# A change to a kernel

A Trainium2 kernel in raw Bass. Each change is traced through the code before it is run; then its result is given, and at the end why.

## The inputs

From the reference program:

~~~python
kernel_name = 'mk_xattn_ffn_d2_seqx_r8_412e62'
~~~

The reference program's inputs, by name, type and shape:

~~~text
x: float32 [8, 128, 256]
ctx_2048: float32 [8, 128, 256]
L0_xattn_encoding: float32 [2, 1, 1, 256, 8]
L0_xattn_Wq: float32 [128, 128]
L0_xattn_bq: float32 [128]
L0_xattn_Wk: float32 [128, 128]
L0_xattn_bk: float32 [128]
L0_xattn_Wv: float32 [128, 128]
L0_xattn_bv: float32 [128]
L0_xattn_Wm: float32 [128, 128]
L0_xattn_bm: float32 [128]
L0_ffn_router_weight: float32 [16, 256]
L0_ffn_e_bias: float32 [16]
L0_ffn_w_up: float32 [16, 256, 128]
L0_ffn_w_down: float32 [16, 128, 256]
L0_ffn_shared_up: float32 [256, 512]
L0_ffn_shared_down: float32 [512, 256]
L1_xattn_Wq: float32 [256, 256]
L1_xattn_Wk: float32 [256, 256]
L1_xattn_Wv: float32 [256, 256]
L1_ffn_W: float32 [256, 256]
L1_ffn_bias: float32 [256]
L1_ffn_rw1: float32 [64, 256]
L1_ffn_rb1: float32 [64]
L1_ffn_rw2: float32 [32, 64]
L1_ffn_rb2: float32 [32]
L1_ffn_A: float32 [16, 16, 256]
L1_ffn_B: float32 [16, 256, 16]
L1_ffn_gates: float32 [16]
~~~

## The kernel

This version passes the check below. Parts that the changes do not touch are left out, as marked.

~~~python
import math
from contextlib import ExitStack
import numpy as np
import concourse.bass as bass
from concourse import mybir
F32 = mybir.dt.float32
BF16 = mybir.dt.bfloat16
I32 = mybir.dt.int32
ALU = mybir.AluOpType
ACT = mybir.ActivationFunctionType
AX_X = mybir.AxisListType.X
P = 128
NB = 8
# ... lines 14 to 53 left out
def build(nc, t, out):
    with ExitStack() as ctx:
# ... lines 56 to 59 left out
        psum = ctx.enter_context(nc.psum_tensor("psum", [P, 8, 512], F32))
# ... lines 61 to 106 left out
        before = sb("before", [P, P], BF16)
        ones16 = sb("ones16", [P, P], BF16)
        page_no = sb("page_no", [P, TILES, NE])
        earlier = sb("earlier", [P, 4, 4])
# ... lines 111 to 156 left out
        misc_full = sem("misc_full")
        misc_free = sem("misc_free")
        st_full = sem("st_full")
        exp_done = sem("exp_done")
        pv_done = sem("pv_done")
# ... lines 162 to 164 left out
        v_taken = sem("v_taken")
# ... lines 166 to 206 left out
        scattered = sem("scattered")
        tile_in = [sem(f"tile_in{i}") for i in range(IN_DEPTH)]
        cT_full = sem("cT_full")
        cT_free = sem("cT_free")
        k_full = sem("k_full")
        k_squared = sem("k_squared")
        k_scaled = sem("k_scaled")
        kT_full = sem("kT_full")
        k_hi = sem("k_hi")
        k_rest = sem("k_rest")
        k_mid = sem("k_mid")
        k_lo = sem("k_lo")
        k_out = [sem(f"k_out{i}") for i in range(2)]
        t_full = sem("t_full")
        t_done = sem("t_done")
        u_full = sem("u_full")
        w_done = sem("w_done")
        r_done = sem("r_done")
        s_done = sem("s_done")
        d_full = sem("d_full")
        y_out = sem("y_out")
        y_stored = [sem(f"y_stored{i}") for i in range(OUT_DEPTH)]
        gathered = [sem(f"gathered{i}") for i in range(NB)]
        xt_full = sem("xt_full")
        xt_free = sem("xt_free")
        wm_full = sem("wm_full")
        lg_full = sem("lg_full")
        lg_taken = sem("lg_taken")
        hot_ready = sem("hot_ready")
        rank_full = sem("rank_full")
        k_raw = sem("k_raw")
        slots_ready = sem("slots_ready")
        dve_step = sem("dve_step")
        pool_step = sem("pool_step")
        def misc(u):
            return psum[:, 4 + (u % 3 if u < A_END else u % 2), :]
        def exp_buf(k):
            return psum[:, 2 * (k % 2):2 * (k % 2) + 2, :]
        def pv_bank(i):
            return psum[:, 6 + i, :]
        def ffn_x(b):
            return (qstk if b < NB // 2 else kstk)[2][:].rearrange("p k n -> p (k n)").bitcast(F32)[
                :, (b % 4) * D:(b % 4 + 1) * D]
        def f32_of(stack):
            return stack[:].rearrange("p k n -> p (k n)").bitcast(F32)
        def tile_x(n):
            k = n % IN_DEPTH
            return prob[k // 2][:, (k % 2) * 2 * D:(k % 2 + 1) * 2 * D]
        def tile_xT(n):
            return xnT[:].rearrange("p f n -> p (f n)")[:, (n % 4) * 2 * D:(n % 4 + 1) * 2 * D]
        def tile_y(n):
            k = n % OUT_DEPTH
            return f32_of((kstk[0], qstk[1])[k // 2])[:, (k % 2) * 2 * D:(k % 2 + 1) * 2 * D]
        def tile_w(n, t_):
            at = 2 * (n % 2) + t_
            return f32_of(qstk[0])[:, at * D:(at + 1) * D]
        def k_parts(p):
            home = (kstk[1][:].rearrange("p k n -> p (k n)"), wa[:].rearrange("p w c -> p (w c)").bitcast(BF16),
                    qstk[2][:].rearrange("p k n -> p (k n)"), kstk[2][:].rearrange("p k n -> p (k n)"))[p]
            return home[:, 0:6 * D].rearrange("p (t q n) -> p t q n", t=2, q=3)
        def k_flat(p):
            return (qkn[:].rearrange("p t n -> p (t n)"), rope_ab[:, 1].rearrange("p t n -> p (t n)"), pvT[:],
                    rope[:].rearrange("p t n -> p (t n)"))[p]
        def k_squares(p):
            return prob[1 + p // 2][:, (p % 2) * 2 * D:(p % 2 + 1) * 2 * D]
        def gather_buf(b, k):
            return wup[:].rearrange("p f e i -> p (f e i)")[:, (2 * b + k) * D:(2 * b + k + 1) * D]
        def tiles_of(n):
            return range(2 * n, min(2 * n + 2, TILES))
        def pair_rows(dram, n):
            return dram[2 * n * P:min(2 * n + 2, TILES) * P, :].rearrange("(t p) d -> p t d", p=P)
        def used(buf, n):
            return buf[:, 0:len(tiles_of(n)) * D]
        def times_of(r, n, depth):
            return len([m for m in range(n) if m % depth == r])
        def owners_on(engine):
            return nc.values_load_multi_w_load_instructions(
                owner_i[0:1, 0:TILES], engines=[engine], min_val=0, max_val=NE - 1, bass_reorder=False,
                skip_runtime_bounds_check_because="counted from zero and clamped to the last expert on chip")[1]
        MAXES = {0: [[(1, 0), (1, 1)], [(1, 2), (1, 3)], [(1, 4)], [(1, 5)], [(1, 6)], [(1, 7)], [(2, 0)], [(2, 1)]],
# ... lines 287 to 294 stand in the diff
            u += [("q", b + 3)] if b + 3 < NB and spot == 1 else []
            u += [("k", b + 3)] if b + 3 < NB and spot == 5 else []
            u += [("v+wm", b)] if spot == 9 else []
            return u
        def banks_of(use):
            return 2 if use[0] == "max" else 1
        def count(uses, steps, flags, b):
            return sum(len(uses(spot, *flags(b))) for spot in range(2 * steps))
        PROLOGUE = ([("cb", 0), ("k", 0), ("q", 0), ("v", 0), ("k", 1), ("q", 1)]
                    + [("max", 0, n) for n in range(4)] + [("k", 2), ("max", 0, 4), ("q", 2)]
                    + [("max", 0, 5), ("maxT", 0, 0), ("max", 0, 6), ("max", 0, 7)])
        FIRST = 2
        PRO_AT, N_PRO = {}, 0
        for use_ in PROLOGUE:
            PRO_AT[use_] = N_PRO
            N_PRO += banks_of(use_)
        A_AT, A_END = {}, N_PRO
        for b_ in range(NB):
            for spot_ in range(2 * PAIRS):
                for use_ in a_uses(b_, spot_):
                    A_AT[use_] = A_END
                    A_END += banks_of(use_)
        def first_use(start, uses, steps, flags, b):
            if isinstance(b, int):
                return start + sum(count(uses, steps, flags, x) for x in range(b))
            per = count(uses, steps, flags, 1)
            return start + count(uses, steps, flags, 0) - per + per * b
        CHUNK = NCH // 4
        FFN_IN = 16 * (2 * 4 + 2)
        B_EARLY = 6
        N_SHARED = NCH - NE
        B_END = A_END
        C_PRO = [("v", 0), ("xT", 0), ("q", 0), ("xT", 1), ("qT", 0), ("q", 1), ("xT", 2), ("qT", 1), ("q", 2)]
        C_STEPS = 4
        AHEAD = {"v": 1, "o": -1, "xT": 3, "q": 3, "qT": 2}
        D_EARLY = {(5, 6): ("dxT", 0), (5, 7): ("dxT", 1), (6, 1): ("dxT", 2), (6, 2): ("dxT", 3),
                   (6, 6): ("dh", 0), (7, 3): ("dlg", 0)}
        def c_uses(spot, o, m, t, pqk, late):
            u = [("v",)] if m and spot == 0 else []
            u += [("qT",)] if t and spot == 3 else []
            u += [("o",)] if o and spot == 4 else []
            u += [("xT",)] if pqk and spot == 5 else []
            u += [("q",)] if pqk and spot == 7 else []
            u += [D_EARLY[late, spot]] if (late, spot) in D_EARLY else []
            return u
        def c_flags(b):
            return b > 0, b < NB - 1, b < NB - 2, b < NB - 3, b * (b > 4)
        def c_index(flags, use):
            return [x for spot in range(2 * C_STEPS) for x in c_uses(spot, *flags)].index(use)
        C_FIRST = B_END + len(C_PRO)
        def c_base(b):
            return first_use(C_FIRST, c_uses, C_STEPS, c_flags, b)
        C_END = c_base(NB)
        D_USES = [("o",), ("dxT", 4), ("dxT", 5), ("dxT", 6), ("dxT", 7), ("dh", 1), ("dlg", 1)]
        def d_index(use):
            return C_END + D_USES.index(use)
        def xt_bank(b):
            return psum[:, 4 + b % 2, :]
        wm_bank, lg_bank, rank_bank = psum[:, 6, 0:D], psum[:, 7, 0:NB * NE], psum[:, 6, 0:P + NE]
        def y_banks(y):
            return psum[:, 2:4, :] if y % 2 == 0 else psum[:, 6:8, :]
        def stack_rows(par, ten, half):
            return scr[par, ten].rearrange("(k r) n -> r k n", r=P)[:, 4 * half:4 * half + 4, :]
        def parts_count(b):
            return 96 * (b // SETS + 1) + 16 * (b % SETS == 0)
        def ones_of(eng, par):
            halves = vt[par][:].rearrange("m a (g t j) r -> m (a g) t j r", g=2, t=2)
            eng.memset(halves[:, :, 0, :, 24:25], 1.0)
            eng.memset(halves[:, :, 1, :, 17:18], 1.0).then_inc(pv_free, 1)
        def add_factors(eng):
            eng.tensor_tensor(qk[:], rope_ab[:, 0], rope_ab[:, 1], ALU.add).then_inc(qk_ready, 1)
        def take_rest(eng, par):
            eng.tensor_tensor(qk_rest[:], qk[:], parts[par][:, :, 0, :], ALU.subtract).then_inc(rest_done, 1)
        def take_third(eng, par, tens=slice(0, 2)):
            eng.tensor_tensor(parts[par][:, tens, 2, :], qk_rest[:, tens, :], parts[par][:, tens, 1, :], ALU.subtract
                              ).then_inc(lo_done, 1)
        block = ctx.enter_context(nc.Block())
        @block.sync
        def _(sp):
            def by_channel(par, ten, first, n):
# ... lines 375 to 423 left out
            def max_rows(b, half, ready):
                sp.wait_ge(misc_free, ready)
                sp.dma_start(qstk[b % SETS][MAX_ROW:MAX_ROW + 41:8, 4 * half:4 * half + 4, :],
                             mT[:, half, :]).then_inc(mrow_in[half], 16)
            def rows_at(b, half):
                max_rows(b, half, A_AT["maxT", b, half] + 1)
# ... lines 430 to 517 left out
        def _(pe):
# ... lines 519 to 524 left out
            def values(b, bank):
                for mb in range(2):
                    last = nc.tensor.matmul(bank[:, mb * P:(mb + 1) * P], ctx_all[:, b, mb * P:(mb + 1) * P],
                                            wa[:, 4, :], start=True, stop=True)
                return last
            def max_scores(par, pair, banks):
                for nb in range(2):
                    for s in range(2):
                        rows = slice(ROWS * s, ROWS * s + ROWS)
                        last = nc.tensor.matmul(banks[s][:, nb * D:(nb + 1) * D],
                                                qstk[par][rows, pair, nb * P:(nb + 1) * P], kstk[par][rows, pair, :],
                                                start=True, stop=True)
                last.then_inc(misc_full, 2)
            def max_transpose(half, bank):
                o = bank.bitcast(BF16)
                for nb in range(2):
                    last = nc.tensor.transpose(o[0:24, nb * P:(nb + 1) * P],
                                               mpart[:, half, nb, :], eye16[:])
                last.then_inc(misc_full, 1)
            def scores(b, k, first=False):
                if not first:
                    pe.wait_ge(exp_done, b * PAIRS + k)
                if k % 4 == 0:
                    pe.wait_ge(mrow_in[k // 4], 16 * (b + 1))
                for mb in range(2):
                    for s in range(2):
                        rows = slice(ROWS * s, ROWS * s + ROWS)
                        last = nc.tensor.matmul(exp_buf(k)[:, s, mb * D:(mb + 1) * D],
                                                kstk[b % SETS][rows, k, mb * P:(mb + 1) * P],
                                                qstk[b % SETS][rows, k, :], start=True, stop=True)
                last.then_inc(st_full, 1)
            def pv(b, t):
                pe.wait_ge(exp_done, b * PAIRS + 2 * t + 3)
                if t == 0:
                    pe.wait_ge(pv_free, b + 2)
                    pe.wait_ge(v_taken, b)
                g, low = t // 2, t % 2 == 0
                for mb in range(2):
                    for j in range(4):
                        k, s = 2 * t + j // 2, j % 2
                        last = nc.tensor.matmul(
                            pv_bank(1)[32 * j:32 * j + 32, g * D:(g + 1) * D],
                            vt[b % 2][:, mb, 4 * t + j, 8:40] if low else vt[b % 2][:, mb, 4 * t + j, 0:32],
                            prob[(b * PAIRS + k) % 3][:, (2 * s + mb) * D:(2 * s + mb + 1) * D],
                            start=(low and mb == 0), stop=(not low and mb == 1), skip_group_check=True)
                last.then_inc(pv_done, 1)
            def turn_x(b):
                pe.wait_ge(xn_ready, NB + b + 1)
                if b < 2:
                    pe.wait_ge(misc_free, A_END)
                else:
                    pe.wait_ge(xt_free, b - 1)
                for f in range(2):
                    last = nc.tensor.transpose(xt_bank(b)[:, f * P:(f + 1) * P], ffn_x(b)[:, f * P:(f + 1) * P], eye[:])
                last.then_inc(xt_full, 1)
            def output(bank):
                return nc.tensor.matmul(bank, wa[:, 5, :], o3[:], start=True, stop=True)
            pe.wait_ge(w_in, 32)
            nc.tensor.matmul(misc(0)[:, 0:1], wa[:, 5, :], cols[:, 4:5], start=True, stop=True).then_inc(misc_full, 1)
            for use in PROLOGUE[1:]:
                kind, b = use[0:2]
                u = PRO_AT[use]
                if u + banks_of(use) > 3:
                    pe.wait_ge(misc_free, u - 3 + banks_of(use))
                if kind == "q":
                    pe.wait_ge(xn_ready, b + 1)
                    project(b, 0, misc(u))
                elif kind == "k":
                    pe.wait_ge(ctx_in[b], 16)
                    project(b, 2, misc(u))
                elif kind == "v":
                    values(0, misc(u)).then_inc(misc_full, 1)
                elif kind == "maxT":
                    pe.wait_ge(eye_in, 32)
                    pe.wait_ge(neg_done, 1)
                    max_transpose(0, misc(u))
                else:
                    if use[2] % 4 == 0:
                        pe.wait_ge(stack_in[0][use[2] // 4], 32)
                    max_scores(0, use[2], (misc(u), misc(u + 1)))
            scores(0, 0, first=True)
# ... lines 606 to 611 stand in the diff
                    max_scores(b % SETS, use[2], (bank, misc(u + 1)))
                elif kind == "q":
                    pe.wait_ge(xn_ready, b + 1)
                    project(b, 0, bank)
                elif kind == "k":
                    pe.wait_ge(ctx_rest, 16)
                    project(b, 2, bank)
                elif kind == "maxT":
                    pe.wait_ge(neg_done, 2 * b + use[2] + 1)
                    max_transpose(use[2], bank)
                else:
                    if b + 1 < NB:
                        last = values(b + 1, bank[:, 0:D])
                    if b:
                        pe.wait_ge(o3_ready, b)
                        last = output(bank[:, D:2 * D])
                    last.then_inc(misc_full, 1)
            for b in range(NB):
                for spot in range(2 * PAIRS):
                    step = spot // 2
                    if spot % 4 == 3:
                        pv(b, step // 2)
                    elif spot % 2:
                        pass
                    elif step < PAIRS - 1:
                        scores(b, step + 1)
                    elif b + 1 < NB:
                        scores(b + 1, 0)
                    for use in a_uses(b, spot):
                        a_use(use, misc(A_AT[use]), A_AT[use])
                    if b == NB - 1 and spot in (12, 14):
                        turn_x(spot // 2 - 6)
            def transposes(blocks, bank):
                for n, blk in enumerate(blocks):
                    last = nc.tensor.transpose(bank[:, n * P:(n + 1) * P], blk, eye[:])
                last.then_inc(misc_full, 1)
            def up(c, g):
                n = c * N_SHARED + g
                if n >= 2:
                    pe.wait_ge(relu_done, n - 1)
                else:
                    pe.wait_ge(k_raw, n + 1)
                pe.wait_ge(xt_free, 4 * c + 4)
                for f in range(2):
                    last = nc.tensor.matmul(psum[:, n % 2, :], wup[:, f, NE + g, :],
                                            xnT[:, f, c * HALF:(c + 1) * HALF], start=(f == 0), stop=(f == 1))
                last.then_inc(h_full, 1)
            def down(c, g):
                n = c * N_SHARED + g
                pe.wait_ge(a_done, n + 1)
                if n == 0:
                    pe.wait_ge(k_raw, CTX_PAIRS)
                if n == N_SHARED:
                    pe.wait_ge(lg_taken, 1)
                    pe.wait_ge(slots_ready, 1)
                for j in range(4):
                    last = nc.tensor.matmul(y_banks(c)[:, j // 2, (j % 2) * D:(j % 2 + 1) * D],
                                            act2[n % 2][:, j * P:(j + 1) * P], wdn[:, NE + g, :],
                                            start=(g == 0 and j % 2 == 0), stop=(g == N_SHARED - 1),
                                            skip_group_check=True)
                if g == N_SHARED - 1:
                    last.then_inc(y_full, 1)
            def logits(b):
                pe.wait_ge(xt_free, b + 1)
                if b == 0:
                    pe.wait_ge(pv_free, NB + 2)
                for f in range(2):
                    last = nc.tensor.matmul(lg_bank[:, b * NE:(b + 1) * NE], xnT[:, f, b * P:(b + 1) * P], wr[:, f, :],
                                            start=(f == 0), stop=(f == 1))
                last.then_inc(lg_full, 1)
            def rank():
                pe.wait_ge(const_ready, 2)
                pe.wait_ge(hot_ready, 1)
                h16 = hot16[:].rearrange("p b e -> p (b e)")
                nc.tensor.matmul(rank_bank[:, 0:P], before[:], h16, start=True, stop=False, skip_group_check=True)
                for s in range(1, NB):
                    nc.tensor.matmul(rank_bank[:, s * NE:P], ones16[:], h16[:, 0:P - s * NE], start=False,
                                     stop=(s == NB - 1), skip_group_check=True)
                for b in range(NB):
                    last = nc.tensor.matmul(rank_bank[:, P:P + NE], ones16[:], hot16[:, b, :], start=(b == 0),
# ... lines 692 to 761 left out
            def c_use(kind, b, par, bank, u):
# ... lines 763 to 765 left out
                elif kind == "q":
                    pe.wait_ge(misc_free, u)
# ... lines 768 to 851 left out
            for n, (kind, b) in enumerate(C_PRO):
                u = B_END + n
                if n >= 2:
                    pe.wait_ge(misc_free, u - 1)
                c_use(kind, b, b % 2, misc(u), u)
# ... lines 857 to 861 left out
            def slot_c(b0, i, shape):
                b = b0 + 2 * i
                o, m, t2, pqk, late = flags = c_flags(shape)
                n = 0
                for spot in range(2 * C_STEPS):
                    step = spot // 2
                    if spot % 2:
# ... lines 869 to 875 left out
                    for kind, *what in c_uses(spot, *flags):
                        u = c_base(b) + n
                        if kind in ("dxT", "dh", "dlg"):
                            pe.wait_ge(misc_free, u - 1 if kind == "dxT" else u)
                            d_use(kind, what[0], misc(u))
                            n += 1
                            continue
                        pe.wait_ge(misc_free, u - 1)
                        c_use(kind, b + AHEAD[kind], (b0 + AHEAD[kind]) % 2, misc(c_base(b0) + n), u)
# ... lines 885 to 890 left out
            def ring(use):
                u = d_index(use)
                if use[0] == "o":
                    pe.wait_ge(misc_free, u - 1)
                    c_use("o", NB - 1, 1, misc(u), u)
                else:
                    pe.wait_ge(misc_free, u - 1 if use[0] == "dxT" else u)
                    d_use(*use, misc(u))
# ... lines 899 to 920 left out
            pe.wait_ge(misc_free, C_END)
# ... lines 922 to 951 left out
        def _(act):
# ... lines 953 to 964 left out
            def take_values(b):
                u = A_AT["v+wm", b - 1]
# ... lines 967 to 969 left out
                nc.scalar.copy(vt[b % 2][:, :, :, 8:16], misc(u)[:, 0:D].rearrange("m (a h d) -> m a h d", a=2, d=HD)
                               ).then_inc(v_taken, 1)
# ... lines 972 to 1088 left out
            def second_parts_c(u, par):
                act.wait_ge(misc_free, u + 1)
                nc.scalar.copy(parts[par][:, 0, 1, :], qk_rest[:, 0, :]).then_inc(mid_done, 1)
            for n, (kind, b) in enumerate(C_PRO):
                u = B_END + n
                if kind == "q":
                    squares(b, u, misc(u))
                    guess_roots(b)
                elif kind == "qT":
                    act.wait_ge(parts_out[b % 2], parts_count(NB - 2 + b))
                    first_parts_c(u, misc(u), b % 2, None)
                    second_parts_c(u, b % 2)
            def silu_exp(c, u):
                act.wait_ge(misc_full, u + 1)
                nc.scalar.activation(eh[:], misc(u)[:, 0:D], ACT.Exp, bias=nrb1[:, 1:2], scale=-1.0
# ... lines 1104 to 1107 left out
            def slot_c(b0, i, shape):
                b = b0 + 2 * i
                o, m, t2, pqk, late = flags = c_flags(shape)
                for k in range(C_STEPS):
# ... lines 1112 to 1118 left out
                    if t2 and k == 0 and shape:
                        squares(b + 2, c_base(b) - 1, misc(c_base(b0) - 1))
                        guess_roots(b + 2)
                    if t2 and k == 2:
                        n = c_index(flags, ("qT",))
                        first_parts_c(c_base(b) + n, misc(c_base(b0) + n), b0 % 2, (b0 + 2) // 2 + i)
# ... lines 1125 to 1145 left out
        def _(pool):
            steps = Steps(pool, pool_step)
            def rotate(ready):
                pool.wait_ge(misc_free, ready)
# ... lines 1150 to 1156 left out
            def negate(ready, half):
                pool.wait_ge(misc_free, ready)
# ... lines 1159 to 1186 left out
            def negate_at(b, half):
                negate(A_AT["max", b, 4 * half + 3] + 2, half)
# ... lines 1189 to 1198 left out
            for b in range(NB):
# ... lines 1200 to 1203 left out
                if b + 3 < NB:
                    rotate(A_AT["k", b + 3] + 1)
                    rest(b + 3, (b + 3) % 2)
                    if b + 4 < NB:
                        pool.wait_ge(misc_free, PRO_AT["q", 2] + 1 if b == 0 else A_AT["q", b + 2] + 1)
# ... lines 1209 to 1252 left out
        def _(dve):
# ... lines 1254 to 1291 left out
            def factors(ten, bank):
# ... lines 1293 to 1296 left out
                last.then_inc(misc_free, 1)
# ... lines 1298 to 1300 left out
            def row_max(pair, s, bank):
                half, p4 = pair // 4, pair % 4
                nc.vector.tensor_reduce(mx[:, half, :, 4 * s + p4:4 * s + p4 + 1],
                                        bank.rearrange("n (b m) -> n b m", b=2), AX_X, ALU.max).then_inc(misc_free, 1)
            def take_maxT(half, bank):
                nc.vector.tensor_copy(mT[:, half, :], bank.bitcast(BF16)[0:24, 0:D]).then_inc(misc_free, 1)
            def add_output(b, bank):
                xb = rows_of(b)
                return nc.vector.scalar_tensor_tensor(out=xb, in0=bank[:, D:2 * D], scalar=cb[:], in1=xb,
                                                      op0=ALU.add, op1=ALU.add)
            def flip(b):
                dve.wait_ge(pv_done, b * QUADS + QUADS)
                nc.vector.transpose(pvT[:], pv_bank(1)).then_inc(pv_free, 1)
                dve.wait_ge(pv_free, b + 3)
                nc.vector.reciprocal(den[:].rearrange("p (x t) -> p x t", t=2),
                                     pvT[:].rearrange("p (x r) -> p x r", r=32)[:, :, 2 * HD:2 * HD + 2]
                                     ).then_inc(den_ready, 1)
            def flip_back(b):
                dve.wait_ge(o2_ready, b + 1)
                nc.vector.transpose(o3[:], o2[:]).then_inc(o3_ready, 1)
            nc.vector.memset(lead[:], -0.5 * math.log(KAPPA / HD))
            steps.then(nc.vector.memset(vt[0][:], 0.0))
            ones_of(nc.vector, 0)
            dve.wait_ge(x_in[0], 16)
            norm_stats(0, FIRST)
            for b in range(FIRST):
                normalize(b, b)
            dve.wait_ge(w_in, 32)
            nc.vector.memset(fill[:, 0], 0.0)
            nc.vector.memset(fill[:, 1, 1], 0.0)
            nc.vector.tensor_copy(fill[:, 1, 0], cols[:, 7:8].broadcast_to((P, D))).then_inc(fill_set, 1)
            dve.wait_ge(rope_in, 16)
            steps.then(nc.vector.tensor_scalar(rope[:, 1, :], rope[:, 1, :], cols[:, 6:7], None, ALU.mult))
            for use in PROLOGUE:
                kind, b = use[0:2]
                u = PRO_AT[use]
                dve.wait_ge(misc_full, u + banks_of(use))
                if kind == "cb":
                    nc.vector.tensor_scalar(cb[:], misc(u)[:, 0:1], cols[:, 5:6], None, ALU.add).then_inc(misc_free, 1)
                elif kind == "v":
                    take_values(0, misc(u)).then_inc(misc_free, 1)
                elif kind == "max":
                    for s in range(2):
                        row_max(use[2], s, misc(u + s))
                elif kind == "maxT":
                    take_maxT(0, misc(u))
                else:
                    if b and kind == "k":
                        dve.wait_ge(qk_ready, b + 1)
                    factors(int(kind == "k"), misc(u))
                    if (kind, b) == ("q", 0):
                        dve.wait_ge(misc_free, u + 1)
                        dve.wait_ge(qk_ready, 1)
                        add_factors(nc.vector)
                        dve.wait_ge(x_in[1], 16)
                        bn_stats_of(FIRST, 2)
                        dve.wait_ge(hi_done, 1)
                        take_rest(nc.vector, 0)
                        bn_stats_of(FIRST + 2, 2)
                        dve.wait_ge(mid_done, 1)
                        take_third(nc.vector, 0)
                    if (kind, b) == ("q", 1):
                        norm_stats(FIRST, NB - FIRST, 4)
                        normalize(2, 0)
                        nc.vector.tensor_scalar(nmean[:], mv[:, :, 0], -1.0, None, ALU.mult).then_inc(stats_ready, 1)
            def a_use(use, bank, u):
                kind, b = use[0:2]
                dve.wait_ge(misc_full, u + banks_of(use))
                if kind == "max":
                    if use[2] % 4 == 0:
                        dve.wait_ge(neg_done, 2 * (b - 1) + use[2] // 4 + 1)
                    for s in range(2):
                        row_max(use[2], s, misc(u + s))
                elif kind == "q":
                    dve.wait_ge(qk_ready, b + 1)
                    factors(0, bank)
                elif kind == "k":
                    factors(1, bank)
                elif kind == "maxT":
                    if b:
# ... lines 1381 to 1388 stand in the diff
                        nc.vector.drain().then_inc(misc_free, 1)
            for b in range(NB):
                for spot in range(2 * PAIRS):
                    if spot == 1 and b:
                        flip(b - 1)
                    if spot == 6 and b:
                        flip_back(b - 1)
                    for use in a_uses(b, spot):
                        a_use(use, misc(A_AT[use]), A_AT[use])
                    if spot == 2 and b == NB - 1:
                        bn_stats_of(0, 4)
                    if spot == 6 and b == NB - 1:
                        steps.then(bn_stats_of(4, B_EARLY - 4))
                        means(0, B_EARLY)
                        dve.wait_ge(st_full, (NB - 2) * PAIRS)
                        for early in range(2):
                            center_ffn(early)
                    if spot == 9 and b == NB - 1:
                        dve.wait_ge(misc_free, A_AT["v+wm", b] + 1)
                        steps.then(bn_stats_of(B_EARLY, 1))
                        means(B_EARLY, 1)
                        for early in range(2, NB - 1):
                            center_ffn(early)
                        roots_ffn(0, NB - 1)
            flip(NB - 1)
            for i in range(2):
                nc.vector.memset(vt[i][:, :, :, 16:17], 1.0)
            flip_back(NB - 1)
            def spread(small, big, n):
                return small.unsqueeze(2).broadcast_to((P, big, n))
            def pick(hot_o, peak, v, groups, n):
                num = rows[:, 3 * NE:3 * NE + n] if n == NE else rows[:, 4 * NE - n:4 * NE]
                num = num.unsqueeze(1).broadcast_to((P, groups, n))
                th = hot_t[:].rearrange("p b e -> p (b e)")[:, 0:groups * n].rearrange("p (b e) -> p b e", e=n)
                low = top_i[:, 0:groups]
                steps.then(nc.vector.tensor_reduce(peak.unsqueeze(2), v, AX_X, ALU.max))
                steps.then(nc.vector.tensor_tensor(th, v, spread(peak, groups, n), ALU.is_equal))
                steps.then(nc.vector.tensor_tensor(th, th, num, ALU.mult))
                steps.then(nc.vector.tensor_reduce(low.unsqueeze(2), th, AX_X, ALU.min))
                steps.then(nc.vector.tensor_tensor(hot_o, num, spread(low, groups, n), ALU.is_equal))
            def drop(v, hot_i):
                steps.then(nc.vector.scalar_tensor_tensor(out=v, in0=hot_i, scalar=-3.0e38, in1=v,
                                                          op0=ALU.mult, op1=ALU.add))
            dve.wait_ge(ffn_in, FFN_IN)
            dve.wait_ge(wm_full, 1)
            xb = xall[:, NB - 1, :]
            steps.then(nc.vector.scalar_tensor_tensor(out=xb, in0=wm_bank, scalar=cb[:], in1=xb, op0=ALU.add, op1=ALU.add))
            steps.then(bn_stats_of(NB - 1, 1))
            means(NB - 1, 1)
            center_ffn(NB - 1)
            roots_ffn(NB - 1, 1)
            dve.wait_ge(lg_full, NB)
            nc.vector.tensor_tensor(sc[:], lg_bank.rearrange("p (b e) -> p b e", e=NE), spread(rstd[:], NB, NE), ALU.mult
                                    ).then_inc(lg_taken, 1)
            nc.vector.tensor_tensor(inv_var[:], rstd[:], rstd[:], ALU.mult)
            dve.wait_ge(sig_ready, 1)
            steps.then(nc.vector.tensor_scalar(sc[:], sc[:], 1.0, None, ALU.add))
            steps.then(nc.vector.reciprocal(sc[:], sc[:]))
            steps.then(nc.vector.tensor_tensor(sel_s[:], sc[:], rows[:, 0:NE].unsqueeze(1).broadcast_to(
                (P, NB, NE)), ALU.add))
            s4 = sel_s[:].rearrange("p b (g e) -> p (b g) e", g=4)
            nc.vector.tensor_tensor(pair_sum[:, :, 0:3], s4[:, :, 0:3], s4[:, :, 1:4], ALU.add)
            nc.vector.tensor_tensor(pair_sum[:, :, 3:5], s4[:, :, 0:2], s4[:, :, 2:4], ALU.add)
            steps.then(nc.vector.tensor_tensor(pair_sum[:, :, 5:6], s4[:, :, 0:1], s4[:, :, 3:4], ALU.add))
            steps.then(nc.vector.tensor_reduce(gsum[:].rearrange("p b g -> p (b g)").unsqueeze(2),
                                               pair_sum[:], AX_X, ALU.max))
            other = gsum[:].unsqueeze(2).broadcast_to((P, NB, 4, 4))
            own = gsum[:].unsqueeze(3).broadcast_to((P, NB, 4, 4))
            before_me = earlier[:].unsqueeze(1).broadcast_to((P, NB, 4, 4))
            dve.wait_ge(const_ready, 1)
            nc.vector.tensor_tensor(beats[:, 0], other, own, ALU.is_gt)
            steps.then(nc.vector.tensor_tensor(beats[:, 1], other, own, ALU.is_equal))
            steps.then(nc.vector.tensor_tensor(beats[:, 1], beats[:, 1], before_me, ALU.mult))
            steps.then(nc.vector.tensor_tensor(beats[:, 0], beats[:, 0], beats[:, 1], ALU.add))
            steps.then(nc.vector.tensor_reduce(gsum[:].rearrange("p b g -> p (b g)").unsqueeze(2),
                                               beats[:, 0].rearrange("p b g j -> p (b g) j"), AX_X, ALU.add))
            steps.then(nc.vector.tensor_scalar(gsum[:], gsum[:], 2.0, None, ALU.is_lt))
            steps.then(nc.vector.tensor_tensor(
                s4, s4, spread(gsum[:].rearrange("p b g -> p (b g)"), NB * 4, 4), ALU.mult))
            pick(hot[0][:], top[0][:], sel_s[:], NB, NE)
            drop(sel_s[:], hot[0][:])
            pick(hot[1][:], top[0][:], sel_s[:], NB, NE)
            nc.vector.tensor_tensor(hot16[:], hot[0][:], hot[1][:], ALU.add).then_inc(hot_ready, 1)
            dve.wait_ge(rank_full, 1)
            ahead, count_ = rank_bank[:, 0:P].rearrange("p (b e) -> p b e", e=NE), rank_bank[:, P:P + NE]
            per = [P, 2, NB, NE]
            steps.then(nc.vector.tensor_scalar(pages[:, 0, :], count_, float(P - 1), None, ALU.add))
            steps.then(nc.vector.tensor_scalar(pages[:, 1, :], pages[:, 0, :], 7, None,
                                               ALU.logical_shift_right))
            nc.vector.memset(page_end[:, 0:1], 0.0)
            steps.then(nc.vector.tensor_tensor_scan(page_end[:, 1:NE + 1], pages[:, 1, :], pages[:, 1, :], 0.0,
# ... lines 1480 to 1565 left out
            def scale_queries(b, bank):
# ... lines 1567 to 1572 left out
                nc.vector.tensor_tensor(heads(qkn[:, 0]), heads(bank[:, 0:D]),
                                        rs[:].unsqueeze(2).broadcast_to((P, 32, HD)), ALU.mult).then_inc(misc_free, 1)
            def c_use(kind, par, bank, b):
                if kind == "xT":
                    nc.vector.tensor_copy(xT1[:], bank[:, 0:D].rearrange("p (f n) -> p f n", f=2)
                                          ).then_inc(misc_free, 1)
# ... lines 1579 to 1586 left out
                elif kind == "qT":
# ... lines 1588 to 1591 left out
                    nc.vector.tensor_tensor(qk_rest[:, 0, :], bank[:, 0:D], parts[par][:, 0, 0, :], ALU.subtract
                                            ).then_inc(misc_free, 1)
                elif kind == "v":
                    nc.vector.tensor_copy(vt[par][:].rearrange("m a h r -> m (a h) r")[:, :, 8:16],
                                          bank[:, 0:D].rearrange("m (h d) -> m h d", d=HD)).then_inc(misc_free, 1)
                else:
                    nc.vector.tensor_tensor(rows_of(b), bank[:, 0:D], rows_of(b), ALU.add).then_inc(misc_free, 1)
# ... lines 1599 to 1610 left out
            def c_pro(use):
                n = C_PRO.index(use)
                dve.wait_ge(misc_full, B_END + n + 1)
                c_use(use[0], use[1] % 2, misc(B_END + n), use[1])
# ... lines 1615 to 1647 left out
            def d_use(kind, n, bank):
                if kind == "dxT":
                    nc.vector.tensor_copy(xnT[:, :, n * P:(n + 1) * P],
                                          bank[:, 0:D].rearrange("p (f n) -> p f n", f=2)).then_inc(misc_free, 1)
                    if n % 4 < 2:
                        normalize(n + 2, n % 2)
                elif kind == "dh":
# ... lines 1655 to 1658 left out
                    nc.vector.tensor_tensor(eh[:], eh[:], zh[:], ALU.mult).then_inc(misc_free, 1)
                else:
# ... lines 1661 to 1671 left out
                    if n == 0:
                        nc.vector.drain().then_inc(misc_free, 1)
                    else:
                        weights_of(1)
            def weights_of(c):
# ... lines 1677 to 1684 left out
                if c:
                    ins.then_inc(misc_free, 1)
                    dve.wait_ge(misc_free, d_index(("dlg", 1)) + 1)
                else:
                    steps.then(ins)
            def slot_c(b0, i, shape):
                b = b0 + 2 * i
                o, m, t2, pqk, late = flags = c_flags(shape)
# ... lines 1693 to 1695 left out
                for spot in range(2 * C_STEPS):
                    if spot in (3, 7):
                        divide_c(b, spot // 7)
                    for kind, *what in c_uses(spot, *flags):
                        dve.wait_ge(misc_full, c_base(b) + n + 1)
                        if what:
                            d_use(kind, what[0], misc(c_base(b) + n))
# ... lines 1703 to 1706 left out
                        c_use(kind, (b0 + AHEAD[kind]) % 2, misc(c_base(b0) + n), b + AHEAD[kind])
                        n += 1
                    if spot == 4 and shape == 5:
# ... lines 1710 to 1712 left out
                    if spot == 5 and shape == 7:
# ... lines 1714 to 1719 left out
            def ring(use):
                u = d_index(use)
                dve.wait_ge(misc_full, u + 1)
                if use[0] == "o":
                    c_use("o", 1, misc(u), NB - 1)
                else:
                    d_use(*use, misc(u))
# ... lines 1727 to 1741 left out
            dve.wait_ge(misc_free, d_index(("o",)) + 1)
# ... lines 1743 to 1766 left out
def layouts(inp):
# ... lines 1768 to 1777 left out
    wq, wk, wv, wm = (a[f"L0_xattn_W{x}"] for x in "qkvm")
    bq, bk, bv, bm = (a[f"L0_xattn_b{x}"] for x in "qkvm")
    wa = np.concatenate([wq[c0].T, wq[c0_rot].T, wk[c0].T, wk[c0_rot].T, wv[v0].T, wm[:, o0].T], axis=1)
# ... lines 1781 to 1824 left out
~~~

## The check

Each version is built for the chip and then run in the instruction-level simulator with its race detector on. The run must end, and the outputs must be finite and agree with the reference within bounds. A version can fail by a data race, a semaphore race, a deadlock, NaN or inf, wrong values, a read of memory that it has not written, or a refusal by the build. The simulator fills memory that was never written with NaN and refuses most reads of bytes that still belong to an earlier tile.

## Change 1, to the kernel above

~~~diff
--- before.py
+++ after.py
@@ -287,8 +287,8 @@
                  6: [[(7, k + 2)] if k < 6 else [] for k in range(8)],
                  7: [[]] * 8}
         MAXES.update({b: [[(b + 1, k + 2) if k < 6 else (b + 2, k - 6)] for k in range(8)] for b in range(1, 6)})
-        MAXT = {0: {2: (0, 1), 8: (1, 0), 14: (1, 1)}, 7: {}}
-        MAXT.update({b: {6: (b + 1, 0), 14: (b + 1, 1)} for b in range(1, 7)})
+        MAXT = {0: {2: (0, 1), 8: (1, 0), 15: (1, 1)}, 7: {}}
+        MAXT.update({b: {7: (b + 1, 0), 15: (b + 1, 1)} for b in range(1, 7)})
         def a_uses(b, spot):
             u = [("max", *x) for x in MAXES[b][spot // 2]] if spot % 2 == 0 else []
             u += [("maxT", *MAXT[b][spot])] if spot in MAXT[b] else []
@@ -606,6 +606,9 @@
             def a_use(use, bank, u):
                 kind, b = use[0:2]
                 pe.wait_ge(misc_free, u - 3 + banks_of(use))
+                for from_b in range(NB - 1):
+                    if u <= A_AT["v+wm", from_b] + 3 < u + banks_of(use):
+                        pe.wait_ge(v_taken, from_b + 1)
                 if kind == "max":
                     if use[2] % 4 == 0:
                         pe.wait_ge(stack_in[b % SETS][use[2] // 4], 32 * (b // SETS + 1))
@@ -1381,8 +1384,6 @@
                         dve.wait_ge(mrow_in[use[2]], 16 * b)
                     take_maxT(use[2], bank)
                 else:
-                    if b + 1 < NB:
-                        dve.wait_ge(v_taken, b + 1)
                     if b:
                         add_output(b - 1, bank).then_inc(misc_free, 1)
                     else:
~~~

### Trace

1. The hunks, in order.
 - Hunk 1 moves entries of `MAXT`: (1,1) from spot 14 to 15 for b=0, and for b=1..6 from spots 6 and 14 to 7 and 15.
 - Hunk 2 adds a `v_taken` wait on PE in `a_use`, for a use whose banks include index `A_AT["v+wm", from_b] + 3`.
 - Hunk 3 removes the `v_taken` wait from DVE's "v+wm" branch, ahead of `add_output` or `drain`. It concerns `misc(u)`, banks 4 to 6.

2. Hunk 1, do ring indices shift? For b=1, spot 6 held ("max",2,5), then ("maxT",2,0). Now spot 6 holds the max and spot 7 the maxT. Nothing else falls at 7, since q is at 1, k at 5 and v+wm at 9. Spot 14 holds max (3,1), and the maxT now follows at 15. The order of uses is unchanged, so every `A_AT` value and bank is unchanged, as are the Pool and SP waits computed from them.

3. Does the later maxT starve anything? On PE, spot 7 now runs `pv(b, 1)` before the maxT, and spot 15 runs `pv(b, 3)` first. `pv(b,3)` waits `exp_done` 8b+9, fed by the scores of batch b already issued by spot 12. `scores(b+1,0)` at spot 14 needs `mrow_in[0]`, from the maxT at spot 7. `scores(b+1,4)` at spot 6 of b+1 needs `mrow_in[1]`, from spot 15 of b. For b=0, (0,1) stays at spot 2 ahead of `scores(0,4)` at spot 6, and (1,0) at 8 comes before 14. For b=7, `MAXT` is empty. No cycle arises.

4. Are `mpart` and `mx` reused too soon? `mpart` half 0 for b+2 is rewritten after max (b+2,3), at spot 2 of b+1, whose index lies after the maxT at spot 7 of b. Half 1 follows max (b+2,7) at spot 10 of b+1, after spot 15 of b. The ring order is unchanged, and `take_maxT` keeps its `mrow_in` wait.

5. Hunk 2, does the guard cover the next writer of the bank? Let A = `A_AT["v+wm", b]`. For b=0..5, spot 10 takes A+1 and A+2, and spot 12 takes A+3 and A+4. Bank A%3 returns at A+3, where `u <= A+3 < u+2` holds and PE waits `v_taken` b+1. For b=6, spot 10 takes A+1 and A+2, spot 15's maxT is A+3, and the guard fires with 7. For b=7 no values are computed. The overwrite is closed.

6. Can the PE wait hang? Before, PE at A+3 waited `misc_free` A+2 (two banks) or A+1 (maxT), each including the v+wm release that DVE gave only after `v_taken` b+1. The demand at this point is therefore the same. No new cycle is seen.

7. Who else relied on that release? `turn_x(0)` and `turn_x(1)` reuse banks 4 and 5, but PE's `pv(7,0)` has already waited `v_taken` 7. `vt` readers on PE keep `pe.wait_ge(v_taken, b)`, and DVE's late `vt` memset follows `pv_done`. Only ACT increments `v_taken`, so no semaphore ambiguity appears.

8. Hunk 3, what else did the removed wait order? For b=1, PE writes `values(b + 1, bank[:, 0:D])` and `output(bank[:, D:2 * D])` into one bank, with a single `misc_full` increment after both. ACT's `nc.scalar.copy(vt[b % 2]..., misc(u)[:, 0:D]...)` reads columns 0:256. DVE's `add_output` reads `bank[:, D:2 * D]`, columns 256:512. Both read all 128 partitions of bank 4+A%3. Does disjointness save them? The Trainium skill's PSUM page states that two engines in one bank and quadrant collide at any columns, ScalarE read with VectorE read included, and may return wrong data.

9. Does another edge order the pair? DVE now waits only `misc_full` A+1, then reads. Its earlier waits concern older uses. ACT's lines ahead of the copy are partly left out, but a wait there on DVE's release would contradict the old code, where DVE's release waited on this very copy's `v_taken`. So the copy does not follow `add_output`, and nothing printed makes `add_output` follow the copy. This holds for b=1..6. For b=0 DVE only drains, and for b=7 ACT takes nothing.

10. Forecast: the maxT move and the overwrite guard hold. The fault expected is the unordered ACT and DVE reads of one PSUM bank, first at the v+wm use of b=1. The residual doubt is whether the detector counts read against read. If it does not, no other failure was found.

Verdict before the run: it fails with a data race (chance of passing: 40 in 100).

### Result

The version failed with a data race.

~~~text
PsumBankConflict: PSUM bank conflict (core 0): Activation READ(psum) and the earlier DVE READ(psum) both use PSUM bank 5, partitions 0-31, and nothing orders them: the earlier instruction is DVE instruction #128 and engine Activation is only synchronized with DVE instructions through #125.
Prior Instruction I-4712 : DVE TensorScalarPtr wait:S[misc_full]>=65 out=[dt.float32@xall_set:[[2048, 128], [1, 256]]] in=[dt.float32@psum_set+2816:[[4096, 128], [1, 256]], dt.float32@cb_set:[[1, 128], [1, 1]], dt.float32@xall_set:[[2048, 128], [1, 256]]] op0=AluOpType.add reverse0=False op1=AluOpType.add reverse1=False apply_transpose=False is_tensor_scalar_addr=False is_scalar_tensor_tensor=True is_tensor_tensor_scan=False negate_second_output=False  update:S[misc_free]++1
Current Instruction I-3283 : ACT TensorCopy wait:S[pv_done]>=4 out=[dt.float32@vt0_set+8:[[1280, 128], [40, 32], [1, 8]]] in=[dt.float32@psum_set+2560:[[4096, 128], [1, 256]]]  update:S[v_taken]++1
~~~

## Trying a fix

Steps 8 and 9 found it: `psum_set+2816` is DVE's `add_output(0, bank)`, `psum_set+2560` ACT's copy into `vt0`, both in bank 5. ACT waits `pv_done`>=4, DVE `misc_full`>=65; hunk 3 removed their order. The repair must restore it only where `add_output` reads.

~~~diff
--- before.py
+++ after.py
@@ -1386,4 +1386,6 @@
                 else:
                     if b:
+                        if b + 1 < NB:
+                            dve.wait_ge(v_taken, b + 1)
                         add_output(b - 1, bank).then_inc(misc_free, 1)
                     else:
~~~

For b=1 to 6 DVE again reads after ACT's copy, in the order that the passing kernel used. At b=0 it only drains, so that release stays free of the wait, and PE's guard at A+3 protects the bank; b=7 has no values. The shifted `maxT` uses keep their ring order. The remaining risk is a hidden dependence on the b=0 wait, or a deadlock of the later `maxT` with left-out ACT or SP lines; both seem small. Chance of passing: 86 in 100.

The patched version passed the check.

The run confirms that the restored order closes the bank conflict and that b=0 needs no such wait in the check; the patched version was not run on a chip. It cures the fault. It gives up DVE's freedom from ACT's copy for b=1 to 6, which leaves PE's guard implied there by DVE's release. Hunk 1 and the b=0 guard stay, though no run tested either alone.

## Why change 1 failed

The deciding rule is in the message and in the Trainium skill's PSUM page: different engines must not be in one bank and quadrant together, whether they read disjoint columns or not. The page measured ScalarE-read with VectorE-read as a collision with wrong data, so a chip is exposed if the reads overlap. This kernel on a chip is not run.

Before change 1, the removed wait made DVE follow ACT's `v_taken` increment.

The trace in hindsight. Steps 8 and 9 decided it, and both hold: step 8 gave the two readers of one bank, and step 9 the missing edge and b=1 as the first case. Step 9 argued around the left-out waits ahead of ACT's copy; the message confirms that ACT has no edge covering this DVE read. Step 3's `exp_done` count and step 7's claim about who increments `v_taken` also rest partly on left-out lines. The result settles step 10's doubt: the checker does count read against read. The trace named no second fault, and the patched version, which passed, showed none.

To carry over. When a cross-engine wait is replaced by a guard on the bank's next writer, check whether the old wait also kept two engines' accesses to one PSUM bank and quadrant apart, reads included, since disjoint columns and read-only access do not prevent a collision.
